# A change to a kernel

A Trainium2 kernel in Tile for eight cores. Each change is traced through the code before it is run; then its result is given, and at the end why.

## The inputs

From the reference program:

~~~python
kernel_name = 'mk_adaln_d1_jaxref_r8_b2aa2c'
~~~

The reference program's inputs, by name, type and shape, before any split over the cores:

~~~text
L0_attn_x: bfloat16 [32, 256, 128]
L0_attn_W_qkv: bfloat16 [3072, 128]
L0_attn_b_qkv: bfloat16 [3072]
L0_attn_W_o: bfloat16 [128, 1024]
L0_attn_b_o: bfloat16 [128]
L0_ffn_gate_weight: bfloat16 [32, 128]
L0_ffn_gate_bias: bfloat16 [32]
L0_ffn_w_gate: bfloat16 [32, 128, 64]
L0_ffn_w_up: bfloat16 [32, 128, 64]
L0_ffn_w_down: bfloat16 [32, 64, 128]
L0_ffn_shared_w_gate: bfloat16 [128, 64]
L0_ffn_shared_w_up: bfloat16 [128, 64]
L0_ffn_shared_w_down: bfloat16 [64, 128]
L0_ffn_anchor_w_gate: bfloat16 [16, 128, 32]
L0_ffn_anchor_w_up: bfloat16 [16, 128, 32]
L0_ffn_anchor_w_down: bfloat16 [16, 32, 128]
L0_c: bfloat16 [32, 128]
L0_wmod: bfloat16 [128, 768]
~~~

## The kernel

This version passes the check below.

~~~python
from contextlib import ExitStack
from concourse import mybir
from concourse.kernels.custom_comms.mesh import tile_mesh_allgather_device
F32 = mybir.dt.float32
BF16 = mybir.dt.bfloat16
ACT = mybir.ActivationFunctionType
ALU = mybir.AluOpType
AX = mybir.AxisListType
NEG = -1.0e30
def input_shard_spec():
    ax = ("core_a", "core_b", "hbm")
    return {"L0_attn_x": (ax, None, None), "L0_c": (ax, None)}
def kernel(tc, ins, outs):
    nc = tc.nc
    x, out = ins["L0_attn_x"], outs[0]
    rg = [list(range(8))]
    V, A, G = nc.vector, nc.scalar, nc.gpsimd
    def mm(o, lhsT, rhs, start, stop):
        nc.tensor.matmul(o, lhsT=lhsT, rhs=rhs, start=start, stop=stop, skip_group_check=True)
    es = ExitStack()
    with es:
        cp = es.enter_context(tc.sbuf_pool(name="const", bufs=1))
        wk = es.enter_context(tc.sbuf_pool(name="work", bufs=2))
        pt = es.enter_context(tc.sbuf_pool(name="pt", bufs=4))
        def ct(shape, dt, name):
            return cp.tile(shape, dt, name=name)
        X = ct([128, 8, 128], BF16, "X")
        xv = x.rearrange("b (k p) d -> p (b k) d", p=128)
        nc.sync.dma_start(out=X[:, 0:4], in_=xv[:, 0:4])
        c4 = ct([4, 128], BF16, "c4")
        nc.scalar.dma_start(out=c4[:], in_=ins["L0_c"][:, :])
        wmod = ct([128, 768], BF16, "wmod")
        nc.scalar.dma_start(out=wmod[:], in_=ins["L0_wmod"][:, :])
        Wn = ct([128, 8, 384], BF16, "Wn")
        wsrc = ins["L0_attn_W_qkv"].rearrange("(j p c) D -> p j (c D)", p=128, c=3)
        nc.sync.dma_start(out=Wn[:, 0:4], in_=wsrc[:, 0:4])
        b8 = ct([8, 384], BF16, "b8")
        nc.scalar.dma_start(out=b8[:], in_=ins["L0_attn_b_qkv"].rearrange("(j e) -> j e", j=8))
        nc.scalar.dma_start(out=Wn[:, 4:8], in_=wsrc[:, 4:8])
        cwB = ct([128, 20, 1024], BF16, "cwB")
        brow = cwB[0:1, 0:3].rearrange("o a b -> o (a b)")
        nc.sync.dma_start(out=brow, in_=ins["L0_attn_b_qkv"].rearrange("(o e) -> o e", o=1))
        nc.sync.dma_start(out=X[:, 4:8], in_=xv[:, 4:8])
        Won = ct([128, 1024], BF16, "Won")
        nc.sync.dma_start(out=Won[:], in_=ins["L0_attn_W_o"][:, :])
        borow = ct([1, 128], BF16, "borow")
        nc.sync.dma_start(out=borow[:], in_=ins["L0_attn_b_o"].rearrange("(o e) -> o e", o=1))
        gwn = ct([32, 128], BF16, "gwn")
        nc.sync.dma_start(out=gwn[:], in_=ins["L0_ffn_gate_weight"][:, :])
        gb16 = ct([128, 32], BF16, "gb16")
        nc.sync.dma_start(
            out=gb16[:],
            in_=ins["L0_ffn_gate_bias"].rearrange("(o e) -> o e", o=1).to_broadcast([128, 32]),
        )
        A.preload_act_table_set("natural_log_exp_and_others")
        ident = ct([128, 128], BF16, "ident")
        G.memset(ident[:], 1.0)
        G.affine_select(
            out=ident[:], in_=ident[:], pattern=[[1, 128]], compare_op=ALU.is_equal,
            fill=0.0, base=0, channel_multiplier=-1,
        )
        ones = ct([128, 128], BF16, "ones")
        V.memset(ones[:], 1.0)
        eps1 = ct([128, 1], F32, "eps1")
        V.memset(eps1[:], 1e-5)
        eps2 = ct([128, 1], F32, "eps2")
        V.memset(eps2[:], 1.1920929e-07)
        mhalf = ct([128, 4], F32, "mhalf")
        V.memset(mhalf[:], -0.5)
        maskM = ct([128, 4, 128], BF16, "maskM")
        G.memset(maskM[:], 0.0)
        G.affine_select(
            out=maskM[:], in_=maskM[:], pattern=[[0, 4], [1, 128]], compare_op=ALU.is_ge,
            fill=NEG, base=0, channel_multiplier=-1,
        )
        WqT = ct([128, 8, 128], BF16, "WqT")
        WkT = ct([128, 8, 128], BF16, "WkT")
        WvT = ct([128, 8, 128], BF16, "WvT")
        wvf = WvT[:].rearrange("p a b -> p (a b)")
        WoTb = ct([128, 4, 8, 128], BF16, "WoTb")
        bcol = ct([128, 3, 8], F32, "bcol")
        bv = ct([1, 1024], BF16, "bv")
        mod = ct([128, 6, 4], F32, "mod")
        gaB = ct([128, 4, 128], F32, "gaB")
        bob = ct([1, 4, 128], BF16, "bob")
        dgb = ct([128, 4, 128], BF16, "dgb")
        gwT = ct([128, 32], BF16, "gwT")
        nT = ct([128, 1024], BF16, "nT")
        qes = ExitStack()
        qkp = qes.enter_context(tc.sbuf_pool(name="qkp", bufs=1))
        qT = qkp.tile([128, 8, 1024], BF16, name="qT")
        kT = qkp.tile([128, 8, 1024], BF16, name="kT")
        X1 = ct([128, 8, 128], F32, "X1")
        h2T = ct([128, 1024], BF16, "h2T")
        cwT = ct([48, 1024], BF16, "cwT")
        outS = ct([128, 8, 128], BF16, "outS")
        cwd = nc.dram_tensor("cwd", [48, 1024], BF16)
        wg = ct([128, 42 * 64], BF16, "wg")
        wu = ct([128, 42 * 64], BF16, "wu")
        wd = ct([128, 21, 128], BF16, "wd")
        mps = es.enter_context(tc.psum_pool(name="mps", bufs=2))
        def mtile(shape, dt, name="m"):
            return mps.tile(shape, dt, name=name, tag="m")
        def rsqrt_act(o, i, scale, eps):
            A.activation(o, i, ACT.Ln, bias=eps, scale=scale)
            A.activation(o, o, ACT.Exp, scale=-0.5)
        scT = ct([128, 2, 4], BF16, "scT")
        scB = ct([128, 2, 4, 128], BF16, "scB")
        def modulation():
            sg = wk.tile([4, 128], F32, name="sg")
            A.activation(sg[:], c4[:], ACT.Exp, scale=-1.0)
            V.tensor_scalar(sg[:], sg[:], 1.0, None, ALU.add)
            V.reciprocal(sg[:], sg[:])
            scf = wk.tile([4, 128], F32, name="scf")
            V.tensor_tensor(scf[:], sg[:], c4[:], ALU.mult)
            sc4 = wk.tile([4, 2, 128], BF16, name="sc4")
            V.tensor_copy(sc4[:, 0], scf[:])
            V.tensor_tensor(sc4[:, 1], scf[:], sc4[:, 0], ALU.subtract)
            scps = mtile([128, 2, 4], BF16)
            for v in range(2):
                nc.tensor.transpose(scps[:, v], sc4[:, v], ident[0:4, 0:4])
            V.tensor_copy(scT[:], scps[:])
            mp = mtile([128, 6, 4], F32)
            for j in range(6):
                for v in range(2):
                    mm(mp[:, j], wmod[:, j * 128:(j + 1) * 128], scT[:, v], j == 0 and v == 0, v == 1)
            V.tensor_copy(mod[:], mp[:])
            V.tensor_scalar(mod[:, 1], mod[:, 1], 1.0, None, ALU.add)
            V.tensor_scalar(mod[:, 4], mod[:, 4], 1.0, None, ALU.add)
        def clamp(o, i, tmp):
            V.tensor_scalar(tmp, i, 0.0, 2.0, ALU.is_ge, ALU.mult)
            V.tensor_scalar(tmp, tmp, -1.0, None, ALU.add)
            V.tensor_tensor(o, i, tmp, ALU.mult)
            V.scalar_tensor_tensor(o, o, 0.25, tmp, ALU.max, ALU.mult)
        def gates():
            for v in range(2):
                G.tensor_copy(scB[:, v], scT[:, v].unsqueeze(2).to_broadcast([128, 4, 128]))
            gps = mtile([128, 4, 128], F32)
            for b in range(4):
                for v in range(2):
                    mm(gps[:, b], scB[:, v, b], wmod[:, 256:384], b == 0 and v == 0, v == 1)
            tg = ct([128, 4, 128], F32, "tg")
            clamp(gaB[:], gps[:], tg[:])
        def gates2():
            tg2 = wk.tile([128, 4], F32, name="tg2")
            gbc = wk.tile([128, 4], F32, name="gbc")
            clamp(gbc[:], mod[:, 5], tg2[:])
            for b in range(4):
                G.tensor_scalar(dgb[:, b], ident[:], gbc[:, b:b + 1], 1.0, ALU.mult, ALU.mult)
        def wo_prep():
            tp = mtile([128, 8, 128], BF16)
            for j in range(8):
                nc.tensor.transpose(tp[:, j], Won[:, j * 128:(j + 1) * 128], ident[:])
            woT = ct([128, 8, 128], BF16, "woT")
            A.copy(woT[:], tp[:])
            for b in range(4):
                G.tensor_tensor(WoTb[:, b], woT[:],
                                gaB[:, b].unsqueeze(1).to_broadcast([128, 8, 128]), ALU.mult)
                G.tensor_tensor(bob[:, b], borow[:], gaB[0:1, b], ALU.mult)
            tp = mtile([128, 32], BF16)
            nc.tensor.transpose(tp[:], gwn[:], ident[0:32, 0:32])
            V.tensor_copy(gwT[:], tp[:])
        def ln1(hb):
            src = X[:, 4 * hb:4 * hb + 4]
            st = wk.tile([128, 4, 6], F32, name="st")
            mv = wk.tile([128, 4, 2], F32, name="mv")
            for k in range(4):
                V.bn_stats(st[:, k], src[:, k])
                V.bn_aggr(mv[:, k], st[:, k])
            rs = wk.tile([128, 4], F32, name="rs")
            rsqrt_act(rs[:], mv[:, :, 1], 1.0, eps1[:])
            xh = wk.tile([128, 4, 128], BF16, name="xh")
            for k in range(4):
                V.tensor_scalar(xh[:, k], src[:, k], mv[:, k, 0:1], rs[:, k:k + 1],
                                ALU.subtract, ALU.mult)
            yield
            tp = mtile([128, 4, 128], BF16)
            for k in range(4):
                nc.tensor.transpose(tp[:, k], xh[:, k], ident[:])
            hT = wk.tile([128, 512], BF16, name="hT")
            hq = wk.tile([128, 512], BF16, name="hq")
            tpf = tp[:].rearrange("p k t -> p (k t)")
            for i in range(2):
                b = 2 * hb + i
                c = slice(i * 256, i * 256 + 256)
                sa, ca = mod[:, 0, b:b + 1], mod[:, 1, b:b + 1]
                V.tensor_scalar(hT[:, c], tpf[:, c], ca, sa, ALU.mult, ALU.add)
                A.activation(hq[:, c], tpf[:, c], ACT.Square, bias=sa, scale=ca)
            yield
            sq = mtile([128, 512], F32)
            mm(sq[:], ones[:], hq[:], True, True)
            rr = wk.tile([128, 512], F32, name="rr")
            rsqrt_act(rr[:], sq[:], 1.0 / 128, eps2[:])
            V.tensor_tensor(nT[:, hb * 512:hb * 512 + 512], hT[:], rr[:], ALU.mult)
        def wqk_prep(c, W, eng):
            tp = mtile([128, 8, 128], BF16)
            for j in range(8):
                nc.tensor.transpose(tp[:, j], Wn[:, j, c * 128:(c + 1) * 128], ident[:])
            if eng is A:
                A.copy(W[:], tp[:])
            else:
                eng.tensor_copy(W[:], tp[:])
        def bias_prep():
            tp = mtile([128, 3, 8], BF16)
            b8v = b8[:].rearrange("j (p c) -> j c p", c=3)
            for c in range(3):
                nc.tensor.transpose(tp[:, c], b8v[:, c], ident[0:8, 0:8])
            V.tensor_copy(bcol[:], tp[:])
        def wv_prep():
            tp = mtile([128, 8, 128], BF16)
            for j in range(8):
                nc.tensor.transpose(tp[:, j], Wn[:, j, 256:384], ident[:])
            wv = wvf.rearrange("p (g par j d) -> p g par j d", g=2, par=2, j=4)
            tv = tp[:].rearrange("p a b -> p (a b)").rearrange(
                "p (g j par d) -> p g par j d", g=2, par=2, j=4)
            for g in range(2):
                V.tensor_copy(wv[:, g], tv[:, g])
            bsrc = brow.rearrange("o (g j par d c) -> o g c par j d", g=2, j=4, par=2, c=3)
            bdst = bv[:].rearrange("o (g par j d) -> o g par j d", g=2, par=2, j=4)
            for g in range(2):
                G.tensor_copy(bdst[:, g], bsrc[:, g, 2])
        def qk(hb, j, c, eng):
            tsl = slice(hb * 512, hb * 512 + 512)
            W, dst = ((WqT, qT), (WkT, kT))[c]
            ps = mtile([128, 512], F32)
            mm(ps[:], W[:, j], nT[:, tsl], True, True)
            if eng is A:
                A.activation(dst[:, j, tsl], ps[:], ACT.Identity, bias=bcol[:, c, j:j + 1])
            else:
                V.tensor_scalar(dst[:, j, tsl], ps[:], bcol[:, c, j:j + 1], None, ALU.add)
        units = [(b, g, par) for b in range(4) for g in range(2) for par in range(2)]
        st_ = {}
        def scores(u, sps):
            b, g, par = units[u]
            P = slice(par * 64, par * 64 + 64)
            t0 = b * 256
            sp = sps.tile([128, 3, 4, 128], F32, name="sp")
            for bank in (0, 2):
                mm(sp[:, bank], ident[:], maskM[:], True, False)
            for i in range(4):
                pr = 4 * g + i
                k0 = kT[P, pr, t0:t0 + 128]
                q0 = qT[P, pr, t0:t0 + 128]
                q1 = qT[P, pr, t0 + 128:t0 + 256]
                mm(sp[:, 0, i], k0, q0, False, True)
                mm(sp[:, 1, i], k0, q1, i == 0, True)
            for i in range(4):
                pr = 4 * g + i
                mm(sp[:, 2, i], kT[P, pr, t0 + 128:t0 + 256], qT[P, pr, t0 + 128:t0 + 256], False, True)
            st_[u] = dict(sp=sp)
        def maxes(u):
            d = st_[u]
            sp = d["sp"]
            nm = pt.tile([128, 8], F32, name="nm")
            V.tensor_reduce(nm[:, 0:4], sp[:, 0:2].rearrange("p a i q -> p i a q"), AX.XY, ALU.max,
                            negate=True)
            V.tensor_reduce(nm[:, 4:8], sp[:, 2], AX.X, ALU.max, negate=True)
            d["nm"] = nm
        def exps(u):
            d = st_[u]
            sp, nm = d["sp"], d["nm"]
            sm = pt.tile([128, 8], F32, name="sm")
            P0 = pt.tile([128, 4, 256], BF16, name="P0")
            P1 = pt.tile([128, 4, 128], BF16, name="P1")
            for i in range(4):
                A.activation(P0[:, i].rearrange("p (a q) -> p a q", a=2), sp[:, 0:2, i], ACT.Exp,
                             bias=nm[:, i:i + 1], accum_out=sm[:, i:i + 1])
            for i in range(4):
                A.activation(P1[:, i], sp[:, 2, i], ACT.Exp, bias=nm[:, 4 + i:5 + i],
                             accum_out=sm[:, 4 + i:5 + i])
            d.update(sm=sm, P0=P0, P1=P1)
        def values(u):
            b, g, par = units[u]
            vp = mtile([128, 2, 256], F32)
            vc = (2 * g + par) * 256
            t0 = b * 256
            mm(vp[:], ones[0:1, :], bv[:, vc:vc + 256].unsqueeze(1).to_broadcast([1, 2, 256]), True, False)
            for k in range(2):
                mm(vp[:, k], nT[:, t0 + k * 128:t0 + k * 128 + 128], wvf[:, vc:vc + 256], False, True)
            st_[u]["vp"] = vp
        def vscale(u):
            d = st_[u]
            r = pt.tile([128, 8], F32, name="r")
            V.reciprocal(r[:], d["sm"][:])
            Vs = pt.tile([128, 8, 64], BF16, name="Vs")
            V.tensor_tensor(Vs[:], d["vp"][:].rearrange("p k (i d) -> p (k i) d", d=64),
                            r[:].unsqueeze(2).to_broadcast([128, 8, 64]), ALU.mult)
            d["Vs"] = Vs
        zts = {}
        def zstep(u, ih):
            b, g, _ = units[u]
            if b not in zts:
                zts[b] = wk.tile([128, 8, 256], BF16, name="zT")
            zp = mtile([128, 2, 256], F32)
            for par, uu in ((0, u - 1), (1, u)):
                P = slice(par * 64, par * 64 + 64)
                d = st_[uu]
                for j in range(2):
                    i = 2 * ih + j
                    mm(zp[P, j], d["Vs"][:, i], d["P0"][:, i], j == 0, False)
                    mm(zp[P, j, 128:256], d["Vs"][:, 4 + i], d["P1"][:, i], False, True)
            j0 = 4 * g + 2 * ih
            V.tensor_copy(zts[b][:, j0:j0 + 2], zp[:])
        def outproj(b):
            zT = zts[b]
            yp = mtile([128, 2, 128], F32)
            for k in range(2):
                mm(yp[:, k], ident[:], X[:, 2 * b + k], k == 0, False)
                mm(yp[:, k], ones[0:1, :], bob[:, b], False, False)
                for j in range(8):
                    mm(yp[:, k], zT[:, j, k * 128:(k + 1) * 128], WoTb[:, b, j], False, j == 7)
            A.copy(X1[:, 2 * b:2 * b + 2], yp[:])
            yield
            src = X1[:, 2 * b:2 * b + 2]
            st = wk.tile([128, 2, 6], F32, name="st2")
            mv = wk.tile([128, 2, 2], F32, name="mv2")
            for k in range(2):
                V.bn_stats(st[:, k], src[:, k])
                V.bn_aggr(mv[:, k], st[:, k])
            rs = wk.tile([128, 2], F32, name="rs2")
            G.tensor_scalar(rs[:], mv[:, :, 1], 1e-5, 1.0, ALU.add, ALU.mult)
            G.tensor_tensor(rs[:], rs[:], mhalf[:, 0:2], ALU.pow)
            yield
            xh = wk.tile([128, 2, 128], BF16, name="xh2")
            for k in range(2):
                V.tensor_scalar(xh[:, k], src[:, k], mv[:, k, 0:1], rs[:, k:k + 1],
                                ALU.subtract, ALU.mult)
            tp = mtile([128, 2, 128], BF16)
            for k in range(2):
                nc.tensor.transpose(tp[:, k], xh[:, k], ident[:])
            V.tensor_scalar(h2T[:, b * 256:b * 256 + 256], tp[:].rearrange("p k t -> p (k t)"),
                            mod[:, 4, b:b + 1], mod[:, 3, b:b + 1], ALU.mult, ALU.add)
        def router(hb):
            t0 = hb * 512
            lp = mtile([128, 4, 32], F32)
            for k in range(4):
                mm(lp[:, k], h2T[:, t0 + k * 128:t0 + (k + 1) * 128], gwT[:], k == 0, True)
            s = wk.tile([128, 4, 32], F32, name="s")
            if hb == 0:
                A.activation(s[:], lp[:], ACT.Exp, scale=-1.0)
                V.tensor_scalar(s[:], s[:], 1.0, None, ALU.add)
                V.reciprocal(s[:], s[:])
            else:
                A.activation(s[:], lp[:], ACT.Tanh, scale=0.5)
                V.tensor_scalar(s[:], s[:], 0.5, 0.5, ALU.mult, ALU.add)
            yield
            scb = wk.tile([128, 4, 4, 8], F32, name="scb")
            scf = scb[:].rearrange("p k a b -> p k (a b)")
            V.tensor_tensor(scf, s[:], gb16[:].unsqueeze(1).to_broadcast([128, 4, 32]), ALU.add)
            m8 = wk.tile([128, 4, 4, 8], F32, name="m8")
            for k in range(4):
                for a in range(4):
                    V.max(m8[:, k, a], scb[:, k, a])
            gs = wk.tile([128, 4, 8], F32, name="gs")
            G.memset(gs[:], NEG)
            V.tensor_tensor(gs[:, :, 0:4], m8[:, :, :, 0], m8[:, :, :, 1], ALU.add)
            gm = wk.tile([128, 4, 8], F32, name="gm")
            for k in range(4):
                V.max(gm[:, k], gs[:, k])
            yield
            pen = wk.tile([128, 4, 4], F32, name="pen")
            V.tensor_tensor(pen[:], gs[:, :, 0:4], gm[:, :, 1:2].to_broadcast([128, 4, 4]), ALU.is_ge)
            V.tensor_scalar(pen[:], pen[:], -1.0, 1.0e30, ALU.add, ALU.mult)
            msk = wk.tile([128, 4, 4, 8], F32, name="msk")
            mskf = msk[:].rearrange("p k a b -> p k (a b)")
            V.tensor_tensor(
                msk[:].rearrange("p k a b -> p (k a) b"), scb[:].rearrange("p k a b -> p (k a) b"),
                pen[:].rearrange("p k a -> p (k a)").unsqueeze(2).to_broadcast([128, 16, 8]), ALU.add)
            t8 = wk.tile([128, 4, 8], F32, name="t8")
            for k in range(4):
                V.max(t8[:, k], mskf[:, k])
            w = wk.tile([128, 4, 32], F32, name="w")
            V.tensor_tensor(w[:], mskf, t8[:, :, 5:6].to_broadcast([128, 4, 32]), ALU.is_ge)
            V.tensor_tensor(w[:], w[:], s[:], ALU.mult)
            ws = wk.tile([128, 4], F32, name="ws")
            V.tensor_reduce(ws[:], w[:], AX.X, ALU.add)
            yield
            V.tensor_scalar(ws[:], ws[:], 1e-20, 5.0, ALU.add, ALU.mult)
            V.reciprocal(ws[:], ws[:])
            cw = wk.tile([128, 4, 48], BF16, name="cw")
            V.tensor_tensor(cw[:, :, 0:32], w[:], ws[:].unsqueeze(2).to_broadcast([128, 4, 32]), ALU.mult)
            oh = wk.tile([128, 4, 16, 2], F32, name="oh")
            V.tensor_tensor(oh[:].rearrange("p k a b -> p k (a b)"), mskf,
                            t8[:, :, 0:1].to_broadcast([128, 4, 32]), ALU.is_ge)
            oh2 = wk.tile([128, 4, 16], F32, name="oh2")
            V.tensor_tensor(oh2[:], oh[:, :, :, 0], oh[:, :, :, 1], ALU.max)
            V.tensor_scalar(cw[:, :, 32:48], oh2[:], 0.1, None, ALU.mult)
            tp = mtile([48, 4, 128], BF16)
            for k in range(4):
                nc.tensor.transpose(tp[:, k], cw[:, k], ident[:])
            hs = slice(t0, t0 + 512)
            V.tensor_copy(cwT[:, hs], tp[:].rearrange("p k t -> p (k t)"))
            nc.sync.dma_start(out=cwd[:, hs], in_=cwT[:, hs])
            ev = cwd[0:32, hs].rearrange("(m e) t -> e m t", e=2)
            for e in range(2):
                nc.sync.dma_start(out=cwB[e * 64:(e + 1) * 64, 0:16, hs],
                                  in_=ev[e].unsqueeze(0).to_broadcast([64, 16, 512]))
            av = cwd[32:48, hs].rearrange("(m e) t -> e m t", e=4)
            for e in range(4):
                nc.sync.dma_start(out=cwB[e * 32:(e + 1) * 32, 16:20, hs],
                                  in_=av[e].unsqueeze(0).to_broadcast([32, 4, 512]))
        def moe_weights():
            V.tensor_copy(wg[0:1, 0:1], nT[0:1, 0:1])
            V.tensor_copy(wu[0:1, 0:1], nT[0:1, 0:1])
            V.tensor_copy(wd[0:1, 0:16, 0:1], nT[0:1, 0:16].unsqueeze(2))
            for t, n in ((wg, "gate"), (wu, "up")):
                nc.sync.dma_start(out=t[:, 0:2048].rearrange("h (e i) -> h e i", i=64),
                                  in_=ins["L0_ffn_w_" + n].rearrange("e h i -> h e i"))
                nc.sync.dma_start(out=t[:, 2048:2560].rearrange("h (e i) -> h e i", i=32),
                                  in_=ins["L0_ffn_anchor_w_" + n].rearrange("e h i -> h e i"))
                nc.sync.dma_start(out=t[:, 2560:2624], in_=ins["L0_ffn_shared_w_" + n][:, :])
            nc.sync.dma_start(out=wd[:, 0:16],
                              in_=ins["L0_ffn_w_down"].rearrange("(m e) i h -> (e i) m h", e=2))
            nc.sync.dma_start(out=wd[:, 16:20],
                              in_=ins["L0_ffn_anchor_w_down"].rearrange("(m e) i h -> (e i) m h", e=4))
            nc.sync.dma_start(out=wd[0:64, 20], in_=ins["L0_ffn_shared_w_down"][:, :])
        modulation()
        for _ in ln1(0):
            pass
        wqk_prep(0, WqT, A)
        wqk_prep(1, WkT, V)
        bias_prep()
        for j in range(4):
            qk(0, j, 0, A)
            qk(0, j, 1, V)
        wv_prep()
        moe_weights()
        def call(f, *a):
            def run():
                f(*a)
                yield
            return run()
        fill = []
        for j in range(4, 8):
            fill += [call(qk, 0, j, 0, A), call(qk, 0, j, 1, A)]
        fill += [call(gates), call(wo_prep), ln1(1), call(gates2)]
        for j in range(8):
            fill += [call(qk, 1, j, 0, A), call(qk, 1, j, 1, A)]
        def step(n=1):
            while n and fill:
                try:
                    next(fill[0])
                    n -= 1
                except StopIteration:
                    fill.pop(0)
        with tc.psum_pool(name="sps", bufs=2) as sps:
            scores(0, sps)
            maxes(0)
            for u in range(16):
                if u:
                    vscale(u - 1)
                if u + 1 < 16:
                    scores(u + 1, sps)
                    maxes(u + 1)
                exps(u)
                if u and u % 2 == 0:
                    zstep(u - 1, 0)
                    zstep(u - 1, 1)
                    if u % 4 == 0:
                        b = u // 4 - 1
                        fill.insert(0, outproj(b))
                        if b == 1:
                            fill.insert(1, router(0))
                step({0: 8, 6: 5, 7: 8, 8: 2}.get(u, 3))
                values(u)
            step(1000)
            vscale(15)
        qes.close()
        lp = es.enter_context(tc.sbuf_pool(name="late", bufs=1, reuse_waits="tile"))
        tail = []
        def fin():
            zstep(15, 0)
            zstep(15, 1)
            yield
            yield from outproj(3)
            yield
            yield from router(1)
        fill.append(fin())
        with tc.psum_pool(name="gup", bufs=2, reuse_waits="tile") as gp:
            for c in range(2):
                hs = slice(c * 512, c * 512 + 512)
                if c == 1:
                    step(1000)
                op = gp.tile([128, 512], F32, name="op")
                order = [20] + list(range(20))
                pend = None
                for i, m in enumerate(order):
                    n = 64 if m == 20 else 128
                    g_ = gp.tile([128, 512], F32, name="g_")
                    u_ = gp.tile([128, 512], F32, name="u_")
                    mm(g_[0:n], wg[:, m * 128:m * 128 + n], h2T[:, hs], True, True)
                    mm(u_[0:n], wu[:, m * 128:m * 128 + n], h2T[:, hs], True, True)
                    if pend is not None:
                        mm(op[:], *pend, i == 1, False)
                    s_ = pt.tile([128, 512], BF16, name="s_")
                    A.activation(s_[0:n], g_[0:n], ACT.Silu)
                    a_ = pt.tile([128, 512], BF16, name="a_")
                    V.tensor_tensor(a_[0:n], u_[0:n], s_[0:n], ALU.mult)
                    if m < 20:
                        a2 = pt.tile([128, 512], BF16, name="a2")
                        eng = G if m % 2 else V
                        eng.tensor_tensor(a2[:], a_[:], cwB[:, m, hs], ALU.mult)
                        a_ = a2
                    pend = (wd[0:n, m], a_[0:n])
                    step(1)
                mm(op[:], *pend, False, True)
                fo = wk.tile([128, 512], BF16, name="fo")
                A.copy(fo[:], op[:])
                fp = gp.tile([128, 4, 128], F32, name="op")
                for t in range(4):
                    mm(fp[:, t], fo[:, t * 128:(t + 1) * 128], dgb[:, 2 * c + t // 2], t == 0, True)
                V.tensor_tensor(outS[:, 4 * c:4 * c + 4], fp[:], X1[:, 4 * c:4 * c + 4], ALU.add)
        every = lp.tile([128, 8, 1024], BF16, name="every")
        mine = outS[:].rearrange("p a b -> p (a b)")
        tile_mesh_allgather_device(tc, every[:], mine, "R p f -> S p R f", replica_groups=rg)
        for r in range(8):
            nc.sync.dma_start(
                out=out[4 * r:4 * r + 4].rearrange("b (k p) d -> p (b k) d", p=128),
                in_=every[:, r].rearrange("p (a d) -> p a d", d=128))
~~~

## The check

Each version is built for the chip and then run in the instruction-level simulator with its race detector on. The run must end, and the outputs must be finite and agree with the reference within bounds. A version can fail by a data race, a semaphore race, a deadlock, NaN or inf, wrong values, a read of memory that it has not written, or a refusal by the build. The simulator fills memory that was never written with NaN and refuses most reads of bytes that still belong to an earlier tile. Tile gives a tile its slot at its first write; tiles of one tag take their slots in the order in which the code first writes them, while other ready work may be reordered; a deadlock over slots is found when the kernel is built.

## Change 1, to the kernel above

~~~diff
--- before.py
+++ after.py
@@ -81,7 +81,7 @@
         bcol = ct([128, 3, 8], F32, "bcol")
         bv = ct([1, 1024], BF16, "bv")
         mod = ct([128, 6, 4], F32, "mod")
-        gaB = ct([128, 4, 128], F32, "gaB")
+        gaB = ct([128, 4, 128], BF16, "gaB")
         bob = ct([1, 4, 128], BF16, "bob")
         dgb = ct([128, 4, 128], BF16, "dgb")
         gwT = ct([128, 32], BF16, "gwT")
@@ -105,7 +105,6 @@
             A.activation(o, i, ACT.Ln, bias=eps, scale=scale)
             A.activation(o, o, ACT.Exp, scale=-0.5)
         scT = ct([128, 2, 4], BF16, "scT")
-        scB = ct([128, 2, 4, 128], BF16, "scB")
         def modulation():
             sg = wk.tile([4, 128], F32, name="sg")
             A.activation(sg[:], c4[:], ACT.Exp, scale=-1.0)
@@ -127,32 +126,30 @@
             V.tensor_copy(mod[:], mp[:])
             V.tensor_scalar(mod[:, 1], mod[:, 1], 1.0, None, ALU.add)
             V.tensor_scalar(mod[:, 4], mod[:, 4], 1.0, None, ALU.add)
-        def clamp(o, i, tmp):
-            V.tensor_scalar(tmp, i, 0.0, 2.0, ALU.is_ge, ALU.mult)
-            V.tensor_scalar(tmp, tmp, -1.0, None, ALU.add)
-            V.tensor_tensor(o, i, tmp, ALU.mult)
-            V.scalar_tensor_tensor(o, o, 0.25, tmp, ALU.max, ALU.mult)
         def gates():
-            for v in range(2):
-                G.tensor_copy(scB[:, v], scT[:, v].unsqueeze(2).to_broadcast([128, 4, 128]))
-            gps = mtile([128, 4, 128], F32)
+            gv = mod[:].rearrange("p (a c) b -> p a c b", a=2)[:, :, 2]
+            gc = ct([128, 2, 4], F32, "gc")
+            sgn = ct([128, 2, 4], F32, "sgn")
+            V.tensor_scalar(sgn[:], gv, 0.0, 2.0, ALU.is_ge, ALU.mult)
+            V.tensor_scalar(sgn[:], sgn[:], -1.0, None, ALU.add)
+            V.tensor_tensor(gc[:], gv, sgn[:], ALU.mult)
+            V.scalar_tensor_tensor(gc[:], gc[:], 0.25, sgn[:], ALU.max, ALU.mult)
+            dga = ct([128, 4, 128], BF16, "dga")
             for b in range(4):
-                for v in range(2):
-                    mm(gps[:, b], scB[:, v, b], wmod[:, 256:384], b == 0 and v == 0, v == 1)
-            tg = ct([128, 4, 128], F32, "tg")
-            clamp(gaB[:], gps[:], tg[:])
-        def gates2():
-            tg2 = wk.tile([128, 4], F32, name="tg2")
-            gbc = wk.tile([128, 4], F32, name="gbc")
-            clamp(gbc[:], mod[:, 5], tg2[:])
+                G.tensor_scalar(dga[:, b], ident[:], gc[:, 0, b:b + 1], 1.0, ALU.mult, ALU.mult)
+            yield
+            yield
+            gp = mtile([128, 4, 128], F32)
+            mm(gp[:], ones[:], dga[:], True, True)
+            A.copy(gaB[:], gp[:])
             for b in range(4):
-                G.tensor_scalar(dgb[:, b], ident[:], gbc[:, b:b + 1], 1.0, ALU.mult, ALU.mult)
-        def wo_prep():
+                G.tensor_scalar(dgb[:, b], ident[:], gc[:, 1, b:b + 1], 1.0, ALU.mult, ALU.mult)
             tp = mtile([128, 8, 128], BF16)
             for j in range(8):
                 nc.tensor.transpose(tp[:, j], Won[:, j * 128:(j + 1) * 128], ident[:])
             woT = ct([128, 8, 128], BF16, "woT")
             A.copy(woT[:], tp[:])
+            yield
             for b in range(4):
                 G.tensor_tensor(WoTb[:, b], woT[:],
                                 gaB[:, b].unsqueeze(1).to_broadcast([128, 8, 128]), ALU.mult)
@@ -161,6 +158,7 @@
             nc.tensor.transpose(tp[:], gwn[:], ident[0:32, 0:32])
             V.tensor_copy(gwT[:], tp[:])
         def ln1(hb):
+            late = hb == 1
             src = X[:, 4 * hb:4 * hb + 4]
             st = wk.tile([128, 4, 6], F32, name="st")
             mv = wk.tile([128, 4, 2], F32, name="mv")
@@ -171,9 +169,12 @@
             rsqrt_act(rs[:], mv[:, :, 1], 1.0, eps1[:])
             xh = wk.tile([128, 4, 128], BF16, name="xh")
             for k in range(4):
-                V.tensor_scalar(xh[:, k], src[:, k], mv[:, k, 0:1], rs[:, k:k + 1],
-                                ALU.subtract, ALU.mult)
-            yield
+                eng = G if late or k == 3 else V
+                eng.tensor_scalar(xh[:, k], src[:, k], mv[:, k, 0:1], rs[:, k:k + 1],
+                                  ALU.subtract, ALU.mult)
+            yield
+            if late:
+                yield
             tp = mtile([128, 4, 128], BF16)
             for k in range(4):
                 nc.tensor.transpose(tp[:, k], xh[:, k], ident[:])
@@ -191,7 +192,7 @@
             mm(sq[:], ones[:], hq[:], True, True)
             rr = wk.tile([128, 512], F32, name="rr")
             rsqrt_act(rr[:], sq[:], 1.0 / 128, eps2[:])
-            V.tensor_tensor(nT[:, hb * 512:hb * 512 + 512], hT[:], rr[:], ALU.mult)
+            (G if late else V).tensor_tensor(nT[:, hb * 512:hb * 512 + 512], hT[:], rr[:], ALU.mult)
         def wqk_prep(c, W, eng):
             tp = mtile([128, 8, 128], BF16)
             for j in range(8):
@@ -265,10 +266,12 @@
             for i in range(4):
                 A.activation(P0[:, i].rearrange("p (a q) -> p a q", a=2), sp[:, 0:2, i], ACT.Exp,
                              bias=nm[:, i:i + 1], accum_out=sm[:, i:i + 1])
+            yield
             for i in range(4):
                 A.activation(P1[:, i], sp[:, 2, i], ACT.Exp, bias=nm[:, 4 + i:5 + i],
                              accum_out=sm[:, 4 + i:5 + i])
             d.update(sm=sm, P0=P0, P1=P1)
+            yield
         def values(u):
             b, g, par = units[u]
             vp = mtile([128, 2, 256], F32)
@@ -287,7 +290,7 @@
                             r[:].unsqueeze(2).to_broadcast([128, 8, 64]), ALU.mult)
             d["Vs"] = Vs
         zts = {}
-        def zstep(u, ih):
+        def zstep(u, ih, eng):
             b, g, _ = units[u]
             if b not in zts:
                 zts[b] = wk.tile([128, 8, 256], BF16, name="zT")
@@ -300,7 +303,10 @@
                     mm(zp[P, j], d["Vs"][:, i], d["P0"][:, i], j == 0, False)
                     mm(zp[P, j, 128:256], d["Vs"][:, 4 + i], d["P1"][:, i], False, True)
             j0 = 4 * g + 2 * ih
-            V.tensor_copy(zts[b][:, j0:j0 + 2], zp[:])
+            if eng is A:
+                A.copy(zts[b][:, j0:j0 + 2], zp[:])
+            else:
+                V.tensor_copy(zts[b][:, j0:j0 + 2], zp[:])
         def outproj(b):
             zT = zts[b]
             yp = mtile([128, 2, 128], F32)
@@ -320,11 +326,11 @@
             rs = wk.tile([128, 2], F32, name="rs2")
             G.tensor_scalar(rs[:], mv[:, :, 1], 1e-5, 1.0, ALU.add, ALU.mult)
             G.tensor_tensor(rs[:], rs[:], mhalf[:, 0:2], ALU.pow)
-            yield
             xh = wk.tile([128, 2, 128], BF16, name="xh2")
             for k in range(2):
-                V.tensor_scalar(xh[:, k], src[:, k], mv[:, k, 0:1], rs[:, k:k + 1],
+                G.tensor_scalar(xh[:, k], src[:, k], mv[:, k, 0:1], rs[:, k:k + 1],
                                 ALU.subtract, ALU.mult)
+            yield
             tp = mtile([128, 2, 128], BF16)
             for k in range(2):
                 nc.tensor.transpose(tp[:, k], xh[:, k], ident[:])
@@ -385,6 +391,7 @@
             oh2 = wk.tile([128, 4, 16], F32, name="oh2")
             V.tensor_tensor(oh2[:], oh[:, :, :, 0], oh[:, :, :, 1], ALU.max)
             V.tensor_scalar(cw[:, :, 32:48], oh2[:], 0.1, None, ALU.mult)
+            yield
             tp = mtile([48, 4, 128], BF16)
             for k in range(4):
                 nc.tensor.transpose(tp[:, k], cw[:, k], ident[:])
@@ -425,91 +432,129 @@
             qk(0, j, 1, V)
         wv_prep()
         moe_weights()
-        def call(f, *a):
-            def run():
-                f(*a)
-                yield
-            return run()
-        fill = []
-        for j in range(4, 8):
-            fill += [call(qk, 0, j, 0, A), call(qk, 0, j, 1, A)]
-        fill += [call(gates), call(wo_prep), ln1(1), call(gates2)]
-        for j in range(8):
-            fill += [call(qk, 1, j, 0, A), call(qk, 1, j, 1, A)]
-        def step(n=1):
-            while n and fill:
-                try:
-                    next(fill[0])
-                    n -= 1
-                except StopIteration:
-                    fill.pop(0)
-        with tc.psum_pool(name="sps", bufs=2) as sps:
+        class Fill:
+            def __init__(self):
+                self.chains = []
+            def add(self, g):
+                self.chains.append(g)
+            def step(self):
+                for g in list(self.chains):
+                    try:
+                        next(g)
+                    except StopIteration:
+                        self.chains.remove(g)
+            def flush(self):
+                while self.chains:
+                    self.step()
+        fill = Fill()
+        qk1 = [(1, j, c) for j in range(8) for c in range(2)]
+        starts = {0: [lambda: ln1(1)], 1: [gates]}
+        nqk = {5: 6, 6: 6, 7: 4}
+        ET = mybir.EngineType
+        with tc.psum_pool(name="sps", bufs=2) as sps, tc.manual_schedule(
+                engines={ET.PE, ET.Activation, ET.DVE}):
             scores(0, sps)
             maxes(0)
             for u in range(16):
                 if u:
                     vscale(u - 1)
                 if u + 1 < 16:
+                    if u == 7:
+                        for _ in range(4):
+                            if qk1:
+                                qk(*qk1.pop(0), V)
                     scores(u + 1, sps)
                     maxes(u + 1)
-                exps(u)
+                e = exps(u)
+                next(e)
                 if u and u % 2 == 0:
-                    zstep(u - 1, 0)
-                    zstep(u - 1, 1)
-                    if u % 4 == 0:
-                        b = u // 4 - 1
-                        fill.insert(0, outproj(b))
-                        if b == 1:
-                            fill.insert(1, router(0))
-                step({0: 8, 6: 5, 7: 8, 8: 2}.get(u, 3))
+                    zstep(u - 1, 0, V if u < 8 else A)
+                    zstep(u - 1, 1, V)
+                if u == 0:
+                    for j in range(4, 8):
+                        qk(0, j, 0, A)
+                        qk(0, j, 1, V)
+                for k in range(min(nqk.get(u, 0), len(qk1))):
+                    qk(*qk1.pop(0), A if k % 3 else V)
+                next(e)
+                for g in starts.get(u, []):
+                    fill.add(g())
+                fill.step()
+                if u and u % 4 == 0:
+                    fill.add(outproj(u // 4 - 1))
+                if u == 11:
+                    fill.add(router(0))
                 values(u)
-            step(1000)
+            fill.flush()
             vscale(15)
         qes.close()
         lp = es.enter_context(tc.sbuf_pool(name="late", bufs=1, reuse_waits="tile"))
-        tail = []
         def fin():
-            zstep(15, 0)
-            zstep(15, 1)
+            zstep(15, 0, A)
+            zstep(15, 1, V)
             yield
             yield from outproj(3)
             yield
             yield from router(1)
-        fill.append(fin())
-        with tc.psum_pool(name="gup", bufs=2, reuse_waits="tile") as gp:
-            for c in range(2):
+        fill.add(fin())
+        with tc.psum_pool(name="gup", bufs=2, reuse_waits="tile") as gp, tc.manual_schedule(
+                engines={ET.PE, ET.Activation, ET.DVE}):
+            items = [(c, m) for c in range(2) for m in [20] + list(range(20))]
+            acc = {}
+            def front(i):
+                c, m = items[i]
                 hs = slice(c * 512, c * 512 + 512)
-                if c == 1:
-                    step(1000)
-                op = gp.tile([128, 512], F32, name="op")
-                order = [20] + list(range(20))
-                pend = None
-                for i, m in enumerate(order):
-                    n = 64 if m == 20 else 128
-                    g_ = gp.tile([128, 512], F32, name="g_")
-                    u_ = gp.tile([128, 512], F32, name="u_")
-                    mm(g_[0:n], wg[:, m * 128:m * 128 + n], h2T[:, hs], True, True)
-                    mm(u_[0:n], wu[:, m * 128:m * 128 + n], h2T[:, hs], True, True)
-                    if pend is not None:
-                        mm(op[:], *pend, i == 1, False)
-                    s_ = pt.tile([128, 512], BF16, name="s_")
-                    A.activation(s_[0:n], g_[0:n], ACT.Silu)
-                    a_ = pt.tile([128, 512], BF16, name="a_")
+                n = 64 if m == 20 else 128
+                g_ = gp.tile([128, 512], F32, name="g_")
+                u_ = gp.tile([128, 512], F32, name="u_")
+                mm(g_[0:n], wg[:, m * 128:m * 128 + n], h2T[:, hs], True, True)
+                mm(u_[0:n], wu[:, m * 128:m * 128 + n], h2T[:, hs], True, True)
+                s_ = pt.tile([128, 512], BF16, name="s_")
+                A.activation(s_[0:n], g_[0:n], ACT.Silu)
+                return g_, u_, s_, n
+            def mid(i, fr):
+                c, m = items[i]
+                hs = slice(c * 512, c * 512 + 512)
+                g_, u_, s_, n = fr
+                a_ = pt.tile([128, 512], BF16, name="a_")
+                if m % 3 == 1:
+                    us = pt.tile([128, 512], BF16, name="us")
+                    A.copy(us[0:n], u_[0:n])
+                    V.tensor_tensor(a_[0:n], us[0:n], s_[0:n], ALU.mult)
+                else:
                     V.tensor_tensor(a_[0:n], u_[0:n], s_[0:n], ALU.mult)
-                    if m < 20:
-                        a2 = pt.tile([128, 512], BF16, name="a2")
-                        eng = G if m % 2 else V
-                        eng.tensor_tensor(a2[:], a_[:], cwB[:, m, hs], ALU.mult)
-                        a_ = a2
-                    pend = (wd[0:n, m], a_[0:n])
-                    step(1)
-                mm(op[:], *pend, False, True)
-                fo = wk.tile([128, 512], BF16, name="fo")
-                A.copy(fo[:], op[:])
-                fp = gp.tile([128, 4, 128], F32, name="op")
-                for t in range(4):
-                    mm(fp[:, t], fo[:, t * 128:(t + 1) * 128], dgb[:, 2 * c + t // 2], t == 0, True)
-                V.tensor_tensor(outS[:, 4 * c:4 * c + 4], fp[:], X1[:, 4 * c:4 * c + 4], ALU.add)
+                if m < 20:
+                    a2 = pt.tile([128, 512], BF16, name="a2")
+                    eng = G if m % 5 in (0, 2, 4) else V
+                    eng.tensor_tensor(a2[:], a_[:], cwB[:, m, hs], ALU.mult)
+                    a_ = a2
+                return a_, n
+            def back(i, am):
+                c, m = items[i]
+                a_, n = am
+                if m == 20:
+                    acc[c] = gp.tile([128, 512], F32, name="op")
+                mm(acc[c][:], wd[0:n, m], a_[0:n], m == 20, m == 19)
+                if m == 19:
+                    fo = wk.tile([128, 512], BF16, name="fo")
+                    A.copy(fo[:], acc[c][:])
+                    fp = gp.tile([128, 4, 128], F32, name="op")
+                    for t in range(4):
+                        mm(fp[:, t], fo[:, t * 128:(t + 1) * 128], dgb[:, 2 * c + t // 2], t == 0, True)
+                    V.tensor_tensor(outS[:, 4 * c:4 * c + 4], fp[:], X1[:, 4 * c:4 * c + 4], ALU.add)
+            fr, am = {}, {}
+            N = len(items)
+            for i in range(N + 4):
+                if i == 20:
+                    fill.flush()
+                if i < N:
+                    fr[i] = front(i)
+                if 0 <= i - 1 < N:
+                    am[i - 1] = mid(i - 1, fr.pop(i - 1))
+                if i < 20:
+                    fill.step()
+                if 0 <= i - 4 < N:
+                    back(i - 4, am.pop(i - 4))
         every = lp.tile([128, 8, 1024], BF16, name="every")
         mine = outS[:].rearrange("p a b -> p (a b)")
         tile_mesh_allgather_device(tc, every[:], mine, "R p f -> S p R f", replica_groups=rg)
~~~

### Trace

1. Hunks in order.
 - `gaB` goes F32 to BF16. `scB`, `clamp`, `gates2` and `wo_prep` go. `gates` becomes a generator with `gc`, `sgn`, `dga` in `const` and an `m` tile `gp`.
 - `ln1` sends some `xh` work to G, and its `nT` product to G for hb=1, with one more yield.
 - `exps` becomes a generator of two parts. `zstep` takes an engine. `outproj` puts `xh2` on G and moves a yield. `router` gains a yield.
 - `Fill` steps every chain once per call. The attention loop and the MoE loop run inside `tc.manual_schedule` for PE, ACT and DVE.
 - MoE splits into `front`/`mid`/`back` with lags 0, 1 and 4, and a `pt` tag `us`.

2. SBUF space. Rough total of the passing code: const 111208, qkp 32768, work 2×16680, pt 4×7264, together 206392 B of about 212992 (208 KiB). Changes: scB −2048, tg −2048, gaB −1024, dga +1024, us 4×1024 = +4096, sum 0. `gc`+`sgn` add 64 and `tg2`+`gbc` remove 64. The total does not grow.

3. `gates` values. `"p (a c) b -> p a c b", a=2` then `[:, :, 2]` picks mod rows 2 and 5, the two gates, shape [128,2,4]. `sgn` is ±1, and `gc` = max(v·sgn, 0.25)·sgn, which is the old clamp. `dga[:, b]` is ident scaled per partition by `gc[:, 0, b]`. `mm(gp[:], ones[:], dga[:], True, True)` sums over partitions, so gp[q,b,t] = gate[t,b] on every q, as `gaB` held before. It is 512 fp32 columns, one bank. The only difference is bf16 rounding of the gate, and `WoTb` was bf16 already. The MLP gate uses the same bf16 diagonal as before.

4. Who writes `WoTb`, `bob`, `dgb`, `gwT` before their reads? `gates` is added at u=1 and stepped there (sgn, gc, dga). u=2 is an empty segment, u=3 does gp, gaB, dgb and woT, u=4 does WoTb, bob and gwT. `outproj(0)` is added after the step of u=4 and first runs at u=5. Closed.

5. `ln1(1)`: u=0 statistics and xh; u=1 empty; u=2 transposes, hT, hq; u=3 sq, rr and nT by G. Readers of the upper nT half: `nqk = {5: 6, 6: 6, 7: 4}` begins at u=5, and `values(8)` comes later. G reads only SBUF (`src`, `mv`, `rs`, `hT`, `rr`), so the PSUM ban in the Trainium skill's PSUM page is not touched. The same holds for `xh2` (X1, mv2, rs2) and `dga`.

6. Are q/k complete before scores? `scores(1)` at u=0 is (0,0,1) and needs j 0–3, written before the loop. `scores(2)` at u=1 needs j 4–7, written at u=0 by `for j in range(4, 8)`. `scores(8)` at u=7 needs hb=1: 6+6 units at u=5, 6, and the `if u == 7` block pops the remaining 4 before `scores`. All 16 are done; `nqk[7]` then finds an empty list.

7. exps/zstep. At even u, `next(e)` writes P0(u), then `zstep(u-1, …)` reads units u−2 and u−1, whose dictionaries were updated in their own second `next(e)`; `vscale(u-1)` ran at the top. Live P0 are u−2..u, three of four slots. `d.update` precedes the final yield and the second `next(e)` reaches it, so `vscale(u)` finds `sm`. Attention PSUM: sp 2×3 banks plus m 2 = 8. `scores(u+1)` needs sp(u−1), read by exps(u−1) in the previous trip.

8. Slot deadlock now that three engines keep program order: is there an `m` tile whose reader is placed after the second following `m` tile? All `m` tiles are read inside their segment except `vp`. `values(u)` ends trip u and `vscale(u)` opens trip u+1, so nothing lies between them for u<15. For u=15, `fill.flush()` stands between. Chains there: outproj(2), added at 12, runs at 13, 14, 15 and ends. router(0), added at 11, runs segments at 12, 13, 14, 15, leaving segment 5. So the flush creates exactly one tile, `tp`, in the slot not held by vp(15). Its V copy needs nothing from vscale. Next, `zp` of `fin` comes after `vscale(15)` in program order. No cycle.

9. Other chains. outproj(1) is added at u=8 and runs at 9, 10, 11; router(0) starts at u=12, so h2T columns 0–511 are written. zT has two slots: b=2 opens at u=10, after outproj(0) read b=0 at u=5; b=3 opens at u=14, after outproj(1) read b=1 at u=9. X1 for b=2 is written at 13.

10. fin: i=0 zsteps; 1–3 outproj(3); 4–8 router(1). Finished before i=20, where the flush finds nothing. `items[21]` is the first c=1 item; its h2T and later cwB reads follow in program order. Router(0)'s cwB writes were issued in the attention flush, before the c=0 reads.

11. MoE rings. g_ and u_ have two slots: `front(i)` needs u_(i−2), read by `mid(i-2)` in trip i−1. PSUM: 3 tags ×2 = 6 banks plus 2. a2: at trip i, mid writes i−1; with four slots it reuses i−5, read by `back` in trip i−1. Live are i−1..i−4, exactly four, and it fits. The m=20 `a_`: item 21 is written in trip 22 and read in trip 25; the fourth later `a_` (item 25) comes in trip 26. `us` and s_ are used inside or one trip apart.

12. op ring: acc0 first written at i=4; at i=24 fo copies it and fp takes slot 2; acc1 at i=25 takes acc0's slot, already read; fp1 at i=45 takes fp0's, read by V. Start at m=20 and stop at m=19 surround each accumulation, in a bank of its own. The last trip i=45 does back(41). `range(N + 4)` covers all. In `mid`, 20%3=2 avoids `us` for n=64; 19%3=1 uses it with n=128.

13. Engine moves. `A.copy(us[0:n], u_[0:n])` and `A.copy(zts…, zp[:])` read PSUM on ScalarE, which is legal, and write SBUF bf16. `us` adds one bf16 rounding in a third of the items. All `zstep` calls pass three arguments, and no removed name (`call`, `step`, `tail`, `scB`) is still referred to.

14. Weighing: nothing unwritten, no cycle and no illegal operand was found. The riskiest point is the in-order `vp(15)` across `fill.flush()`, closed by the flush's one `m` tile, `tp`, being read in its own segment, and next the a2 ring at exactly four. What remains is the exact meaning of `manual_schedule`, which the printed lines do not define, and the bf16 gate rounding ahead of the routing choice. The forecast is a pass.

Verdict before the run: it passes the check (chance of passing: 82 in 100).

### Result

The version passed the check.

## Why change 1 passed

A near version read memory that it had not written, or went out of bounds:

~~~text
concourse.bass_interp.WorkerFailure: Worker process crashed during simulation: 1 (exit code 1), 2 (exit code 1), 3 (exit code 1), 4 (exit code 1), 5 (exit code 1), 6 (exit code 1), 7 (exit code 1), 8 (exit code 1)
Worker 1 raised RuntimeError: Attempt to read data for sbuf tensor nT_153 (id: 33) accessed memory that's uninitialized
(The other workers' errors are in this exception's `raised`, and on stderr.)
~~~

From that version to this one:

~~~diff
--- before.py
+++ after.py
@@ -449,5 +449,5 @@
         fill = Fill()
         qk1 = [(1, j, c) for j in range(8) for c in range(2)]
-        starts = {1: [gates], 2: [lambda: ln1(1)]}
+        starts = {0: [lambda: ln1(1)], 1: [gates]}
         nqk = {5: 6, 6: 6, 7: 4}
         ET = mybir.EngineType
~~~

The riskiest line is the `ln1(1)` start trip. Trip 5 calls `qk(*qk1.pop(0), ...)` on nT columns 512 to 1023, six times, and only afterwards reaches `fill.step()`. The sole writer of those columns is the last segment of `ln1(1)`, the `(G if late else V).tensor_tensor(nT[...])` line. With `late` true the generator has three yields, hence four segments, one per trip.

`starts = {0: [lambda: ln1(1)], 1: [gates]}` runs those segments in trips 0, 1, 2 and 3, so the write is issued two trips before the first `qk1` read. The near version started it at trip 2, so the segments fell in trips 2, 3, 4 and 5. In trip 5 the reads came before `fill.step()` issued the write, and the message reports an uninitialized read of `nT_153`. The message does not name the reading instruction; the first `qk1` matmul of trip 5 is likely.

The rule comes from the code and the message: Tile orders a read only after writes that the program issues before it. The kernel before the change kept one list, with `ln1(1)` ahead of every `call(qk, 1, ...)`, taken strictly from the front.

On a chip. No chip run of this version is shown, and a pass in the simulator leaves that open.

The trace in hindsight. The forecast was right. Step 5 decided it: it placed the nT write in trip 3 and the first reader in trip 5, which is the margin the near version lost. Step 14 ranked `vp(15)` and the a2 ring above it.

Step 2 is false in "work 2×16680" and "together 206392 B" for the passing code: the work tags there sum to 16712 B, `tg2` and `gbc` included, giving 206456 B unpadded. The no-growth conclusion stands.

The result settles the doubt about `manual_schedule` and the bf16 gate rounding for this check only. No step rested on left-out lines.

To carry over. When work is split into generator segments stepped once per loop trip, count the trip in which the last segment writes its buffer and compare it with the first trip that reads it, including whether the step call stands before or after the read in that trip.
